# Rescheduling the down-weight rotation through the first turn, moving one SwiGLU step into the last level, and reordering the first group's mixes on TensorE

A Trainium2 kernel in raw Bass, reviewed for correctness before it was run.

## The reference

~~~python
import numpy as np
import jax
import jax.numpy as jnp
def _softmax(x, axis=-1):
    return jax.nn.softmax(x, axis=axis)
def _gelu(x):
    return jax.nn.gelu(x, approximate=True)
def _silu(x):
    return jax.nn.silu(x)
def _sigmoid(x):
    return jax.nn.sigmoid(x)
def _layernorm(x, axis=-1, eps=1e-05):
    m = jnp.mean(x, axis=axis, keepdims=True)
    v = jnp.var(x, axis=axis, keepdims=True)
    return (x - m) / jnp.sqrt(v + eps)
def _scatter_add(tgt, idx, src, axis=0):
    return tgt.at[idx].add(src)
def _segment_sum(src, seg, n):
    return jax.ops.segment_sum(src, seg, n)
kernel_name = 'mk_seq_postln_d1_jaxref_r8_b5137a'
def setup_inputs(seed: int=0):
    np.random.seed(seed)
    _w = jnp.asarray
    def _L0_attn_setup():
        import jax, jax.numpy as jnp
        import numpy as np
        C = 256
        A = 256
        HS = 64
        H = A // HS
        DMIX = 32
        DDEC = 64
        B, T = (2, 256)
        EPS = 1e-05 * 8.0 ** 2
        key = jax.random.key(seed)
        ks = jax.random.split(key, 20)
        n = lambda i, shape, s=0.02: jax.random.normal(ks[i], shape, dtype=jnp.float32) * s
        return dict(hidden=jax.random.normal(ks[0], (B, T, C), dtype=jnp.float32), time_maa_x=n(1, (1, 1, C), 0.5), time_maa_w=n(2, (1, 1, C), 0.5), time_maa_k=n(3, (1, 1, C), 0.5), time_maa_v=n(4, (1, 1, C), 0.5), time_maa_r=n(5, (1, 1, C), 0.5), time_maa_g=n(6, (1, 1, C), 0.5), time_maa_w1=n(7, (C, DMIX * 5)), time_maa_w2=n(8, (5, DMIX, C)), time_decay=n(9, (1, 1, A), 0.5), time_decay_w1=n(10, (C, DDEC)), time_decay_w2=n(11, (DDEC, A)), time_faaaa=n(12, (H, HS), 0.5), W_r=n(13, (A, C)), W_k=n(14, (A, C)), W_v=n(15, (A, C)), W_g=n(16, (A, C)), W_o=n(17, (C, A)), ln_gamma=jnp.ones((C,), jnp.float32), ln_beta=jnp.zeros((C,), jnp.float32))
    _L0_attn_in = _L0_attn_setup()
    def _L0_ffn_setup():
        import jax, jax.numpy as jnp
        import numpy as np
        HIDDEN = 256
        INTER = 1024
        SCALE = 64.0
        def fwht(x):
            orig_shape = x.shape
            n = orig_shape[-1]
            x = x.reshape(-1, n)
            h = 1
            while h < n:
                x = x.reshape(-1, n // (2 * h), 2, h)
                a, b = (x[:, :, 0, :], x[:, :, 1, :])
                x = jnp.stack([a + b, a - b], axis=2).reshape(-1, n)
                h *= 2
            return (x / jnp.sqrt(jnp.asarray(n, x.dtype))).reshape(orig_shape)
        key = jax.random.key(seed)
        ks = jax.random.split(key, 8)
        inp = jax.random.normal(ks[0], (4, 256, HIDDEN), dtype=jnp.float32)
        SU_ug = jnp.where(jax.random.bernoulli(ks[1], 0.5, (HIDDEN,)), 1.0, -1.0).astype(jnp.float32)
        SU_dp = jnp.where(jax.random.bernoulli(ks[2], 0.5, (INTER,)), 1.0, -1.0).astype(jnp.float32)
        Wscale_ug = jax.random.uniform(ks[3], (2 * INTER,), jnp.float32, 0.5, 1.5)
        Wscale_dp = jax.random.uniform(ks[4], (HIDDEN,), jnp.float32, 0.5, 1.5)
        W_up = jax.random.normal(ks[5], (INTER, HIDDEN), dtype=jnp.float32) * 0.02
        W_gate = jax.random.normal(ks[6], (INTER, HIDDEN), dtype=jnp.float32) * 0.02
        W_down = jax.random.normal(ks[7], (HIDDEN, INTER), dtype=jnp.float32) * 0.02
        return {'input': inp, 'SU_ug': SU_ug, 'SU_dp': SU_dp, 'Wscale_ug': Wscale_ug, 'Wscale_dp': Wscale_dp, 'W_up': W_up, 'W_gate': W_gate, 'W_down': W_down}
    _L0_ffn_in = _L0_ffn_setup()
    _d = {'L0_attn_hidden': _L0_attn_in['hidden'], 'L0_attn_time_maa_x': _L0_attn_in['time_maa_x'], 'L0_attn_time_maa_w': _L0_attn_in['time_maa_w'], 'L0_attn_time_maa_k': _L0_attn_in['time_maa_k'], 'L0_attn_time_maa_v': _L0_attn_in['time_maa_v'], 'L0_attn_time_maa_r': _L0_attn_in['time_maa_r'], 'L0_attn_time_maa_g': _L0_attn_in['time_maa_g'], 'L0_attn_time_maa_w1': _L0_attn_in['time_maa_w1'], 'L0_attn_time_maa_w2': _L0_attn_in['time_maa_w2'], 'L0_attn_time_decay': _L0_attn_in['time_decay'], 'L0_attn_time_decay_w1': _L0_attn_in['time_decay_w1'], 'L0_attn_time_decay_w2': _L0_attn_in['time_decay_w2'], 'L0_attn_time_faaaa': _L0_attn_in['time_faaaa'], 'L0_attn_W_r': _L0_attn_in['W_r'], 'L0_attn_W_k': _L0_attn_in['W_k'], 'L0_attn_W_v': _L0_attn_in['W_v'], 'L0_attn_W_g': _L0_attn_in['W_g'], 'L0_attn_W_o': _L0_attn_in['W_o'], 'L0_attn_ln_gamma': _L0_attn_in['ln_gamma'], 'L0_attn_ln_beta': _L0_attn_in['ln_beta'], 'L0_ffn_SU_ug': _L0_ffn_in['SU_ug'], 'L0_ffn_SU_dp': _L0_ffn_in['SU_dp'], 'L0_ffn_Wscale_ug': _L0_ffn_in['Wscale_ug'], 'L0_ffn_Wscale_dp': _L0_ffn_in['Wscale_dp'], 'L0_ffn_W_up': _L0_ffn_in['W_up'], 'L0_ffn_W_gate': _L0_ffn_in['W_gate'], 'L0_ffn_W_down': _L0_ffn_in['W_down']}
    _x0 = _d['L0_attn_hidden']
    _d['L0_attn_hidden'] = jax.random.normal(jax.random.fold_in(jax.random.key(seed), 1), (1, 1024, 256), dtype=_x0.dtype)
    del _x0
    return _d
def reference(L0_attn_hidden, L0_attn_time_maa_x, L0_attn_time_maa_w, L0_attn_time_maa_k, L0_attn_time_maa_v, L0_attn_time_maa_r, L0_attn_time_maa_g, L0_attn_time_maa_w1, L0_attn_time_maa_w2, L0_attn_time_decay, L0_attn_time_decay_w1, L0_attn_time_decay_w2, L0_attn_time_faaaa, L0_attn_W_r, L0_attn_W_k, L0_attn_W_v, L0_attn_W_g, L0_attn_W_o, L0_attn_ln_gamma, L0_attn_ln_beta, L0_ffn_SU_ug, L0_ffn_SU_dp, L0_ffn_Wscale_ug, L0_ffn_Wscale_dp, L0_ffn_W_up, L0_ffn_W_gate, L0_ffn_W_down):
    def _L0_attn_ref(hidden, time_maa_x, time_maa_w, time_maa_k, time_maa_v, time_maa_r, time_maa_g, time_maa_w1, time_maa_w2, time_decay, time_decay_w1, time_decay_w2, time_faaaa, W_r, W_k, W_v, W_g, W_o, ln_gamma, ln_beta):
        import jax, jax.numpy as jnp
        import numpy as np
        C = 256
        A = 256
        HS = 64
        H = A // HS
        DMIX = 32
        DDEC = 64
        B, T = (2, 256)
        EPS = 1e-05 * 8.0 ** 2
        Bq, Tq, Cq = hidden.shape
        shifted = jnp.pad(hidden, ((0, 0), (1, 0), (0, 0)))[:, :-1]
        xx = shifted - hidden
        xxx = hidden + xx * time_maa_x
        z = jnp.tanh(jnp.einsum('btc,cd->btd', xxx, time_maa_w1)).reshape(Bq, Tq, 5, DMIX)
        mix = jnp.einsum('btfd,fdc->fbtc', z, time_maa_w2)
        mw, mk, mv, mr, mg = (mix[0], mix[1], mix[2], mix[3], mix[4])
        xw = hidden + xx * (time_maa_w + mw)
        xk = hidden + xx * (time_maa_k + mk)
        xv = hidden + xx * (time_maa_v + mv)
        xr = hidden + xx * (time_maa_r + mr)
        xg = hidden + xx * (time_maa_g + mg)
        r = jnp.einsum('btc,ac->bta', xr, W_r)
        k = jnp.einsum('btc,ac->bta', xk, W_k)
        v = jnp.einsum('btc,ac->bta', xv, W_v)
        g = jax.nn.silu(jnp.einsum('btc,ac->bta', xg, W_g))
        dd = jnp.einsum('btd,da->bta', jnp.tanh(jnp.einsum('btc,cd->btd', xw, time_decay_w1)), time_decay_w2) + time_decay
        w = jnp.exp(-jnp.exp(dd))
        rh = r.reshape(Bq, Tq, H, HS).transpose(1, 0, 2, 3)
        kh = k.reshape(Bq, Tq, H, HS).transpose(1, 0, 2, 3)
        vh = v.reshape(Bq, Tq, H, HS).transpose(1, 0, 2, 3)
        wh = w.reshape(Bq, Tq, H, HS).transpose(1, 0, 2, 3)
        u = time_faaaa
        def step(S, inputs):
            r_t, k_t, v_t, w_t = inputs
            kv = k_t[..., :, None] * v_t[..., None, :]
            out_t = jnp.einsum('bhn,bhnm->bhm', r_t, u[None, :, :, None] * kv + S)
            S = kv + w_t[..., :, None] * S
            return (S, out_t)
        S0 = jnp.zeros((Bq, H, HS, HS), dtype=hidden.dtype)
        _, outs = jax.lax.scan(step, S0, (rh, kh, vh, wh))
        out = outs.transpose(1, 0, 2, 3)
        mean = out.mean(-1, keepdims=True)
        var = out.var(-1, keepdims=True)
        out = (out - mean) * jax.lax.rsqrt(var + EPS)
        out = out.reshape(Bq, Tq, Cq) * ln_gamma + ln_beta
        out = out * g
        return jnp.einsum('bta,ca->btc', out, W_o)
    def _L0_ffn_ref(input, SU_ug, SU_dp, Wscale_ug, Wscale_dp, W_up, W_gate, W_down):
        import jax, jax.numpy as jnp
        import numpy as np
        HIDDEN = 256
        INTER = 1024
        SCALE = 64.0
        def fwht(x):
            orig_shape = x.shape
            n = orig_shape[-1]
            x = x.reshape(-1, n)
            h = 1
            while h < n:
                x = x.reshape(-1, n // (2 * h), 2, h)
                a, b = (x[:, :, 0, :], x[:, :, 1, :])
                x = jnp.stack([a + b, a - b], axis=2).reshape(-1, n)
                h *= 2
            return (x / jnp.sqrt(jnp.asarray(n, x.dtype))).reshape(orig_shape)
        n = SU_ug.shape[0]
        x = input.reshape(-1, n)
        x = fwht(x * SU_ug) / SCALE
        x_up = x @ W_up.T * (Wscale_ug[:INTER] * SCALE)
        x_gate = x @ W_gate.T * (Wscale_ug[INTER:] * SCALE)
        x = jax.nn.silu(x_gate) * x_up
        x = fwht(x * SU_dp) / SCALE
        x = x @ W_down.T * (Wscale_dp * SCALE)
        return x.reshape(input.shape)
    x = L0_attn_hidden
    x = _layernorm(x + _L0_attn_ref(x, L0_attn_time_maa_x, L0_attn_time_maa_w, L0_attn_time_maa_k, L0_attn_time_maa_v, L0_attn_time_maa_r, L0_attn_time_maa_g, L0_attn_time_maa_w1, L0_attn_time_maa_w2, L0_attn_time_decay, L0_attn_time_decay_w1, L0_attn_time_decay_w2, L0_attn_time_faaaa, L0_attn_W_r, L0_attn_W_k, L0_attn_W_v, L0_attn_W_g, L0_attn_W_o, L0_attn_ln_gamma, L0_attn_ln_beta), axis=-1)
    x = _layernorm(x + _L0_ffn_ref(x, L0_ffn_SU_ug, L0_ffn_SU_dp, L0_ffn_Wscale_ug, L0_ffn_Wscale_dp, L0_ffn_W_up, L0_ffn_W_gate, L0_ffn_W_down), axis=-1)
    return x
_drawn_inputs = setup_inputs
def setup_inputs(seed=0):
    import zlib
    import numpy as np
    out = dict(_drawn_inputs(seed))
    spreads = {'L0_attn_ln_gamma': (1.0, 0.6), 'L0_attn_ln_beta': (0.0, 0.8)}
    factors = {'L0_attn_time_maa_x': 8.0,
     'L0_attn_time_maa_w': 8.0,
     'L0_attn_time_maa_w1': 7.769,
     'L0_attn_time_maa_w2': 7.753,
     'L0_attn_time_decay': 2.755,
     'L0_attn_time_decay_w1': 8.0,
     'L0_attn_time_decay_w2': 8.0,
     'L0_ffn_Wscale_ug': 3.98,
     'L0_ffn_Wscale_dp': 5.539}
    for name, (base, spread) in spreads.items():
        noise = np.random.default_rng([zlib.crc32(name.encode()), seed]).standard_normal(out[name].shape)
        drawn = base * np.exp(spread * noise) if base else spread * noise
        out[name] = jnp.asarray(drawn.astype(out[name].dtype))
    for name, factor in factors.items():
        out[name] = (out[name] * factor).astype(out[name].dtype)
    return out
~~~

## The kernel before

This version passed the check below.

Parts that the change does not touch are left out, as marked.

~~~python
from contextlib import ExitStack
import concourse.bass as bass
from concourse import mybir
F32 = mybir.dt.float32
F32R = mybir.dt.float32r
U32 = mybir.dt.uint32
ACT = mybir.ActivationFunctionType
ALU = mybir.AluOpType
T = 1024
C = 256
P = 128
CH = C // P
HS = 64
HEADS = C // HS
TG = 256
G = T // TG
Q = 128
J = TG // Q
DMIX = 32
DDEC = 64
INTER = 1024
IT = INTER // P
LEVELS = [1, 2, 4, 8, 16, 32, 64]
HALF = Q // 2
FFN_SCALE = 64.0
GN_EPS = 1e-05 * 8.0 ** 2
LN_EPS = 1e-05
VEC = {}
# ... lines 29 to 34 left out
VCOLS = _at
CONST = {}
# ... lines 37 to 40 left out
CCOLS = _at
PART = {"w": 0, "k": 1, "v": 2, "r": 3, "g": 4}
MIXES = ["w", "k", "r", "v", "g"]
Z_BANK = 5
MIX_BANK = {"w": 6, "k": 1, "r": 0, "v": 7, "g": 5}
DEC1_BANK = 6
DEC2_BANK = 0
PROJ_BANK = {"k": 1, "r": 4, "v": 5, "g": 6}
LEVEL_BANK = [3, 4]
DIAG_BANK = 0
KT_BANK = 1
OUT_BANK = 2
STATE_BANK = [0, 4]
NT_BANK = 3
WO_BANK = 2
UG_BANK = [5, 6]
WD_BANK = [2, 7]
FFN_BANK = 7
DOWN_AT = [0, 2, 5]
HB = 4
LAST_BANK = [7, 2]
def wait_last(eng, sem, value):
    if not isinstance(value, int) or value > 0:
        eng.wait_ge(sem, value)
def build(nc, d):
    with ExitStack() as ctx:
        def sb(name, shape, dt=F32):
            return ctx.enter_context(nc.sbuf_tensor(name, shape, dt))
        def sem(name):
            return ctx.enter_context(nc.semaphore(name))
        def moment_tiles(name, n):
            return {k: sb(f"{name}_{k}", [P, n]) for k in ("sum", "diff", "m2", "sq", "mean", "var", "m2n")}
        bank = [ctx.enter_context(nc.psum_tensor(f"bank{i}", [P, 512], F32)) for i in range(8)]
        xT = sb("xT", [P, CH, TG + 1])
# ... lines 75 to 83 left out
        wgate = sb("wgate", [P, CH, INTER])
        wdownT = sb("wdownT", [P, IT, C])
        wdown = sb("wdown", [P, IT, C])
        wsrow = sb("wsrow", [P, C])
        const = sb("const", [P, CCOLS])
        had, had_neg, ident, heads, masks = (const[:, CONST[n][0]:CONST[n][1]] for n in CONST)
# ... lines 90 to 105 left out
        A = sb("A", [P, J * CH, 2, Q])
        kT = sb("kT", [P, J, CH, P])
        S = sb("S", [P, CH, P])
# ... lines 109 to 135 left out
        L = {n: sem(f"load_{n}") for n in ("vec", "w1", "w2", "dw", "W_k", "W_r", "W_v", "W_g", "W_o", "wup",
# ... lines 137 to 223 left out
        def flat(t):
            return t[:].rearrange("p c t -> p (c t)")
        def half(b, c):
            return bank[b][:, c * TG:(c + 1) * TG]
        def halves(b):
# ... lines 229 to 231 left out
        def _(sp):
# ... lines 233 to 235 left out
            for n in "krvg":
                sp.dma_start(proj[n][:], d["W_" + n]).then_inc(L["W_" + n], 16)
            sp.dma_start(wdownT[:], d["wdown"]).then_inc(L["wdown"], 16)
            sp.dma_start(const[:], d["const"]).then_inc(L["const"], 16)
            def load_xT(g):
# ... lines 241 to 248 left out
            load_xT(1)
            sp.dma_start(wsrow[:], d["wsrow"].to_broadcast([P, C])).then_inc(L["wsrow"], 16)
            sp.dma_start(wup[:], d["wup"]).then_inc(L["wup"], 16)
            sp.dma_start(wgate[:], d["wgate"]).then_inc(L["wgate"], 16)
# ... lines 253 to 268 left out
        def _(pool):
# ... lines 270 to 283 left out
            def scale_k(g, n):
                Ln = LEVELS[n]
                pool.wait_ge(level_psum, 7 * g + n + 1)
                if n == 0:
                    pool.wait_ge(w_ready, g + 1)
                else:
                    pool.wait_ge(wprod, 7 * g + n)
                    pool.wait_ge(k_scaled, 7 * g + n)
# ... lines 292 to 302 left out
            def rsqrt2(r):
                pool.wait_ge(var2_ready, r + 1)
                pool.wait_ge(out_ready, r)
                nc.gpsimd.tensor_tensor(rs2[:], m2["var"][:], neghalf[:, 0:J], ALU.pow).then_inc(rs2_ready, 1)
            def split_low(parts, w, high_ready, highs, done, lo=0, hi=None):
                pool.wait_ge(high_ready, highs)
                nc.gpsimd.tensor_tensor(parts[1][:, lo:hi], w[:, lo:hi], parts[0][:, lo:hi].bitcast(F32),
# ... lines 310 to 316 left out
            def turn(g, first=False, last=False):
                for n in range(7):
                    scale_k(g, n)
                    if first and 2 <= n <= 5:
                        mix_add(1, n - 2)
                    elif not first and n >= 2:
                        h_low(g, n - 2)
                if first:
                    split_low(wu, wup, whi_ready, 1, wu_lo_ready)
                    split_low(wd, wdown, wd_hi_ready, 1, wd_lo_ready, 0, 6)
                else:
                    h_low(g, 5)
                    h_low(g, 6)
                    if not last:
                        h_low(g, 7)
                group_rsqrt(g)
                if first:
                    mix_add(1, 4)
                    split_low(wg, wgate, whi_ready, 2, wg_lo_ready)
                    split_low(wd, wdown, wd_hi_ready, 2, wd_lo_ready, 6, IT)
                elif last:
                    h_low(g, 7)
                else:
                    for i in range(5):
                        if i == 4:
                            rsqrt2(g)
                        mix_add(g + 1, i)
                rsqrt1(g)
                if last:
                    rsqrt2(g)
            for i in range(5):
                mix_add(0, i)
            turn(0, first=True)
            with pool.Fori(1, G - 1) as g:
                turn(g)
            turn(G - 1, last=True)
            for it in range(IT):
                h_low(G, it)
            for j in range(J):
                rsqrt2(G + j)
        @block.scalar
        def _(act):
            act.dma_start(vec[:], d["vec"]).then_inc(L["vec"], 16)
            act.dma_start(w2[:], d["w2"]).then_inc(L["w2"], 16)
            act.dma_start(w2g[:], d["w2g"]).then_inc(L["w2"], 16)
            act.dma_start(dw2[:], d["dw2"]).then_inc(L["dw"], 16)
            def z(g):
                act.wait_ge(z_psum, g + 1)
                wait_last(act, mix_psum, 5 * g)
                nc.scalar.activation(zt[:], half(Z_BANK, 0), ACT.Tanh)
                nc.scalar.activation(ztg[:], bank[Z_BANK][0:DMIX, TG:2 * TG], ACT.Tanh).then_inc(z_tanh, 1)
            def decay_tanh(g):
                act.wait_ge(dec1_psum, g + 1)
                wait_last(act, dec2_psum, g)
                nc.scalar.activation(tdec[:], bank[DEC1_BANK][0:DDEC, 0:TG], ACT.Tanh).then_inc(dec1_tanh, 1)
            def k_out(g):
                act.wait_ge(k_psum, g + 1)
# ... lines 374 to 376 left out
            def decay(g):
                act.wait_ge(dec2_psum, g + 1)
                wait_last(act, w_ready, g)
                for c in range(CH):
                    last = nc.scalar.activation(edec[:, c], half(DEC2_BANK, c), ACT.Exp, bias=vcol("decay", c))
                last.then_inc(exp_ready, 1)
                act.wait_ge(exp_ready, g + 1)
# ... lines 384 to 402 left out
            def bonus_out(g):
                act.wait_ge(bonus_psum, g + 1)
                wait_last(act, diag_written, g)
                nc.scalar.copy(bonus[:], bank[DIAG_BANK][:, 0:J * CH * 2].rearrange("p (a e) -> p a e", e=2)).then_inc(
                    bonus_copied, 1)
            def kT_out(g):
                act.wait_ge(kT_psum, g + 1)
                wait_last(act, st_psum, 2 * g)
                nc.scalar.copy(kT[:], bank[KT_BANK][:].rearrange("p (j c n) -> p j c n", j=J, c=CH)).then_inc(kT_ready, 1)
            def affine(g):
                act.wait_ge(nT_psum, g + 1)
                wait_last(act, og_ready, g)
                for c in range(CH):
                    last = nc.scalar.activation(nT[:, c], half(NT_BANK, c), ACT.Identity, bias=vcol("beta", c),
                                                scale=vcol("gamma", c))
                last.then_inc(nT_ready, 1)
            def y_signed(r):
                act.wait_ge(yT_psum, r + 1)
                act.wait_ge(yu_ready, r)
                nc.scalar.activation(ya[:], half(FFN_BANK, 0), ACT.Copy, scale=vcol("su_ug", 0)).then_inc(ya_ready, 1)
            def x_rotated(r):
                act.wait_ge(xh_psum, r + 1)
                act.wait_ge(ug_psum, IT * r)
                s = 1.0 / (C ** 0.5 * FFN_SCALE)
                nc.scalar.mul(xh[0][:, 0], half(FFN_BANK, 0), s)
                nc.scalar.mul(xh[0][:, 1], half(FFN_BANK, 1), -s).then_inc(xh_ready, 1)
            def silu(r, it):
                act.wait_ge(ug_psum, IT * r + it + 1)
                act.wait_ge(h_ready, IT * r + max(it - 1, 0))
                nc.scalar.activation(sg[:, it % 2], half(UG_BANK[it % 2], 1), ACT.Silu,
                                     scale=wsu[:, IT + it:IT + it + 1]).then_inc(silu_ready, 1)
            def split_high(name, parts, w):
                act.wait_ge(L[name], 16)
                nc.scalar.copy(parts[0][:], w[:]).then_inc(whi_ready, 1)
            def wd_high(pairs, lo, hi):
                act.wait_ge(wd_ready, pairs)
                nc.scalar.copy(wd[0][:, lo:hi], wdown[:, lo:hi]).then_inc(wd_hi_ready, 1)
            def h_high(r, it):
                act.wait_ge(h_ready, IT * r + it + 1)
# ... lines 442 to 450 left out
            def turn(g, first=False, last=False):
                if first:
                    bonus_out(0)
                    z(1)
                    split_high("wup", wu, wup)
                    split_high("wgate", wg, wgate)
                else:
                    x_rotated(g)
                    bonus_out(g)
                    silus(g, 0, 5 if last else IT)
                    if last:
                        silus(g, 5, 6)
                kT_out(g)
                if first:
                    decay_tanh(1)
                    wd_high(3, 0, 6)
                    k_out(1)
                    wd_high(4, 6, IT)
                    affine(0)
                    decay(1)
                    r_out(1)
                    v_out(1)
                    g_out(1)
                    y_signed(1)
                elif last:
                    silus(g, 6, 7)
                    silus(g, 7, IT)
                    affine(g)
                    y_signed(g + 1)
                else:
                    z(g + 1)
                    affine(g)
                    decay_tanh(g + 1)
                    k_out(g + 1)
                    decay(g + 1)
                    r_out(g + 1)
                    v_out(g + 1)
                    y_signed(g + 1)
                    g_out(g + 1)
            act.wait_ge(zeroed, 1)
# ... lines 491 to 508 left out
        def _(dve):
            def token_mix(g):
# ... lines 511 to 517 left out
                last.then_inc(xxx_ready, 1)
            def mix(g, i):
                dve.wait_ge(mix_psum, 5 * g + i + 1)
                wait_last(dve, xm_ready, 5 * g + max(i - 1, 0))
                for c in range(CH):
                    last = nc.vector.scalar_tensor_tensor(mixed[:, i % 2, c], half(MIX_BANK[MIXES[i]], c),
                                                          vcol("maa_" + MIXES[i], c), xx[:, c], ALU.add, ALU.mult)
                last.then_inc(mixed_ready, 1)
# ... lines 526 to 533 left out
            def diagonal(g):
# ... lines 535 to 537 left out
                nc.vector.tensor_tensor(A[:].rearrange("p a e t -> p (a e) t"),
                                        ident.rearrange("p (a t) -> p a t", a=1).to_broadcast([P, n, Q]),
                                        bonus[:].rearrange("p a (e t) -> p (a e) t", t=1).to_broadcast([P, n, Q]),
                                        ALU.mult).then_inc(diag_written, 1)
            def level(g, n, between=None):
                Ln = LEVELS[n]
                nb = TG // (2 * Ln)
# ... lines 545 to 567 left out
                nc.vector.copy_predicated(
                    A[:].rearrange("p a e (b h l) -> p (a e) b h l", h=2, l=Ln)[:, :, :, 1],
                    masks[:, m0:m0 + HALF].bitcast(U32).rearrange("p (a b l) -> p a b l", a=1, l=Ln).to_broadcast(
                        [P, m, nbq, Ln]),
                    bank[LEVEL_BANK[n % 2]][:].rearrange("p (a b l) -> p a b l", a=m, l=Ln)).then_inc(A_copied, 1)
            def state(g, j):
                dve.wait_ge(st_psum, 2 * g + j + 1)
# ... lines 575 to 584 left out
            def moments(g, stat, m, n, eps, parts_done, var_ready):
# ... lines 586 to 593 left out
                nc.vector.tensor_tensor(m["var"][:], m["sq"][:], m["m2n"][:], ALU.add).then_inc(var_ready, 1)
                nc.vector.tensor_scalar(m["mean"][:], m["sum"][:], 0.5, None, ALU.mult).then_inc(parts_done, 1)
            heads_out = bank[OUT_BANK][:].rearrange("p (a n) -> p a n", n=HS)
            def per_head(t):
# ... lines 598 to 636 left out
            def norm1(g, a):
# ... lines 638 to 644 left out
                last.then_inc(y_ready, 1)
            def rotate_down(s):
                a, o = ((wdownT, wdown), (wdown, wdownT))[s]
                if s == 0:
                    dve.wait_ge(L["wdown"], 16)
                else:
                    dve.wait_ge(wd_step, 1)
                a, o = (t[:].rearrange("p (b e l) c -> p b e (l c)", e=2, l=2 - s) for t in (a, o))
                nc.vector.tensor_tensor(o[:, :, 0], a[:, :, 0], a[:, :, 1], ALU.add)
                nc.vector.tensor_tensor(o[:, :, 1], a[:, :, 0], a[:, :, 1], ALU.subtract).then_inc(wd_step, 1)
            def scale_down(i):
                if i == 0:
                    dve.wait_ge(L["wsrow"], 16)
                    dve.wait_ge(wd_step, 2)
                dve.wait_ge(wd_psum, i + 1)
                for e in range(2):
                    it = 2 * i + e
                    last = nc.vector.scalar_tensor_tensor(wdown[:, it], half(WD_BANK[i // 3], e), sdu[:, it:it + 1], wsrow[:],
                                                          ALU.mult, ALU.mult)
                last.then_inc(wd_ready, 1)
            def y_butterfly(r):
                dve.wait_ge(ya_ready, r + 1)
                dve.wait_ge(xh_psum, r)
                nc.vector.scalar_tensor_tensor(yu[:, 0], half(FFN_BANK, 1), vcol("su_ug", 1), ya[:], ALU.mult, ALU.add)
                nc.vector.scalar_tensor_tensor(yu[:, 1], half(FFN_BANK, 1), vcol("su_ug", 1), ya[:], ALU.mult,
                                               ALU.subtract).then_inc(yu_ready, 1)
            def x_low(r):
                dve.wait_ge(xh_ready, r + 1)
                dve.wait_ge(ug_psum, IT * r)
                s = 1.0 / (C ** 0.5 * FFN_SCALE)
                for c in range(CH):
                    last = nc.vector.scalar_tensor_tensor(xh[1][:, c], half(FFN_BANK, c), -s if c else s,
                                                          xh[0][:, c].bitcast(F32), ALU.mult, ALU.subtract)
                last.then_inc(xl_ready, 1)
            def swiglu(r, it):
                dve.wait_ge(silu_ready, IT * r + it + 1)
                dve.wait_ge(hl_ready, IT * r + it + 1 - HB)
                nc.vector.scalar_tensor_tensor(h[:, it % HB], half(UG_BANK[it % 2], 0), wsu[:, it:it + 1], sg[:, it % 2],
                                               ALU.mult, ALU.mult).then_inc(h_ready, 1)
            def residual2(r):
# ... lines 685 to 692 left out
                last.then_inc(stat2_done, 1)
                dve.wait_ge(stat2_done, r)
                moments(r - 1, stat2, m2, C, LN_EPS, mv2_done, var2_ready)
            def norm2(r, a, j0=0, j1=J):
                dve.wait_ge(rs2_ready, r + 1)
                dve.wait_ge(mv2_done, 3 * r)
                dve.wait_ge(stored, 16 * min(r, G) if isinstance(r, int) else 16 * r)
                for j in range(j0, j1):
                    last = nc.vector.tensor_scalar(outs[:, j], a[:, j], m2["mean"][:, j:j + 1], rs2[:, j:j + 1],
                                                   ALU.subtract, ALU.mult)
                last.then_inc(out_ready, 1)
            def turn(g, first=False, last=False):
                if not first:
                    x_low(g)
                for n in range(7):
                    level(g, n, (lambda: swiglu(g, n - 1)) if not first and 1 <= n <= 5 else None)
                    if first:
                        if 1 <= n <= 4:
                            mix(1, n - 1)
                        if n in DOWN_AT:
                            scale_down(DOWN_AT.index(n))
                if not first:
                    swiglu(g, 5)
                if not first and not last:
                    swiglu(g, 6)
                    swiglu(g, 7)
                state(g, 0)
                if first:
                    scale_down(3)
                elif last:
                    swiglu(g, 6)
                else:
                    token_mix(g + 1)
                group_norm(g)
                if last:
                    swiglu(g, 7)
                else:
                    state(g, 1)
                    if not first:
                        mix(g + 1, 0)
                group_norm_apply(g)
                if first:
                    mix(1, 4)
                    gate(0)
                elif last:
                    gate(g)
                else:
                    mix(g + 1, 1)
                    residual2(g)
                    mix(g + 1, 2)
                    gate(g)
                    mix(g + 1, 3)
                    moments2(g, res2, res2_ready)
                    mix(g + 1, 4)
                    norm2(g, res2)
                if first or last:
                    moments1(g, halves(WO_BANK))
                    if last:
                        residual2(g)
                    norm1(g, halves(WO_BANK))
                else:
                    residual1(g)
                    norm1(g, res[:])
                if not last:
                    r_u_k(g + 1)
                y_butterfly(g + 1)
            dve.wait_ge(L["vec"], 16)
            nc.vector.tensor_scalar(wsu[:], vec[:, VEC["ws_up"]:VEC["ws_up"] + 2 * IT], FFN_SCALE, None, ALU.mult)
            nc.vector.tensor_scalar(sdu[:], vec[:, VEC["su_dp"]:VEC["su_dp"] + IT],
                                    1.0 / INTER ** 0.5, None, ALU.mult).then_inc(scales_ready, 1)
            dve.wait_ge(scales_ready, 1)
            dve.wait_ge(zeroed, 1)
            token_mix(0)
            for i in range(5):
                mix(0, i)
            rotate_down(0)
            rotate_down(1)
            r_u_k(0)
            token_mix(1)
# ... lines 772 to 778 left out
            for it in range(IT):
                swiglu(G, it)
                if it == 1:
                    norm2(G - 1, res2)
            for j in range(J):
                moments2(G + j, halves(LAST_BANK[j]), dn_psum, j, j + 1)
                norm2(G + j, halves(LAST_BANK[j]), j, j + 1)
        @block.tensor
        def _(pe):
            def loaded(name, count=16):
                pe.wait_ge(L[name], count)
            def keep_warm(n):
                for _ in range(n):
                    nc.tensor.matmul(bank[LEVEL_BANK[0]][:, 0:TG], xm["w"][:, 0, 0:P], xm["w"][:, 0], start=True, stop=True)
            def z(g):
                pe.wait_ge(xxx_ready, g + 1)
                if isinstance(g, int) and g == 1:
                    pe.wait_ge(v_ready, 1)
                elif not isinstance(g, int):
                    pe.wait_ge(h_ready, IT * g)
                for c in range(CH):
                    nc.tensor.matmul(half(Z_BANK, 0), w1[:, c, 0:P], xxx[:, c], start=c == 0, stop=c == CH - 1)
                for c in range(CH):
                    last = nc.tensor.matmul(bank[Z_BANK][0:DMIX, TG:2 * TG], w1[:, c, P:P + DMIX], xxx[:, c],
                                            start=c == 0, stop=c == CH - 1)
                last.then_inc(z_psum, 1)
            def mix(g, i, early=False):
                n = MIXES[i]
                f = PART[n]
# ... lines 808 to 838 left out
            def channels(g, n, done):
# ... lines 840 to 843 left out
                for a in range(CH):
                    for c in range(CH):
                        last = nc.tensor.matmul(half(PROJ_BANK[n], a), proj[n][:, c, a * P:(a + 1) * P], xm[n][:, c],
                                                start=c == 0, stop=c == CH - 1)
                last.then_inc(done, 1)
            def v(g):
                pe.wait_ge(xm_ready, 5 * g + 4)
                pe.wait_ge(mixed_ready, 5 * g + 5)
                for j in range(J):
                    for c in range(CH):
                        last = nc.tensor.matmul(half(PROJ_BANK["v"], j), xm["v"][:, c, j * Q:(j + 1) * Q],
                                                proj["v"][:, c], start=c == 0, stop=c == CH - 1)
                last.then_inc(v_psum, 1)
            def diagonal(g):
                pe.wait_ge(ruk_ready, g + 1)
                pe.wait_ge(w_ready, g + 1)
                for a in range(J * CH):
                    j, c = divmod(a, CH)
                    last = nc.tensor.matmul(bank[DIAG_BANK][:, 2 * a:2 * a + 2], ruk[:, c, j * Q:(j + 1) * Q], heads,
                                            start=True, stop=True)
                last.then_inc(bonus_psum, 1)
            def level(g, n):
                Ln = LEVELS[n]
                if n == 0:
                    pe.wait_ge(k_ready, g + 1)
                    pe.wait_ge(r_ready, g + 1)
                    wait_last(pe, nT_ready, g)
                elif n == 1:
                    pe.wait_ge(q_scaled, 7 * g + 1)
                    pe.wait_ge(k_scaled, 7 * g + 1)
                    pe.wait_ge(ruk_ready, g + 1)
                else:
                    pe.wait_ge(q_scaled, 7 * g + n)
                    pe.wait_ge(k_scaled, 7 * g + n)
                    pe.wait_ge(A_copied, 7 * g + n - 1)
                for a in range(J * CH):
                    j, c = divmod(a, CH)
                    qq = rq[:, c, :, j * Q:(j + 1) * Q].rearrange("p e (b h l) -> p e b h l", h=2, l=Ln)[:, :, :, 1]
                    last = nc.tensor.matmul(
                        bank[LEVEL_BANK[n % 2]][:, a * Q:(a + 1) * Q].rearrange("p (e b l) -> p e b l", e=2, l=Ln),
                        kq[:, c, j * Q:(j + 1) * Q], qq, start=True, stop=True)
                last.then_inc(level_psum, 1)
            def k_transpose(g, first):
                pe.wait_ge(k_scaled, 7 * g + 7)
                if first:
                    pe.wait_ge(mixed_ready, 5 + 2)
                for a in range(J * CH):
                    j, c = divmod(a, CH)
                    last = nc.tensor.transpose(bank[KT_BANK][:, a * P:(a + 1) * P], kq[:, c, j * Q:(j + 1) * Q], ident)
                last.then_inc(kT_psum, 1)
            def chunk(g, j, first):
                if j == 0:
                    if first:
                        pe.wait_ge(wd_ready, 3)
                    pe.wait_ge(A_copied, 7 * g + 7)
                    pe.wait_ge(q_scaled, 7 * g + 7)
                    pe.wait_ge(v_ready, g + 1)
                    wait_last(pe, y_ready, g)
                wait_last(pe, S_ready, 2 * g + j)
                for c in range(CH):
                    at = j * C + c * P
                    for e in range(2):
                        nc.tensor.matmul(bank[OUT_BANK][:, at + e * HS:at + (e + 1) * HS], rq[:, c, e, j * Q:(j + 1) * Q],
                                         S[:, c, e * HS:(e + 1) * HS], start=True, stop=False)
                        last = nc.tensor.matmul(bank[OUT_BANK][:, at + e * HS:at + (e + 1) * HS], A[:, j * CH + c, e],
                                                vs[:, j, c * P + e * HS:c * P + (e + 1) * HS], start=False, stop=True)
                last.then_inc(o_psum, 1)
                if j == 0:
                    pe.wait_ge(kT_ready, g + 1)
# ... lines 913 to 915 left out
                for c in range(CH):
                    last = nc.tensor.matmul(bank[STATE_BANK[j]][:, c * P:(c + 1) * P], kT[:, j, c],
                                            vs[:, j, c * P:(c + 1) * P], start=True, stop=True)
                last.then_inc(st_psum, 1)
            def norm_transpose(g):
                pe.wait_ge(norm_ready, g + 1)
                for c in range(CH):
                    for j in range(J):
                        last = nc.tensor.transpose(bank[NT_BANK][:, c * TG + j * Q:c * TG + (j + 1) * Q],
                                                   norm[:, j, c * P:(c + 1) * P], ident)
                last.then_inc(nT_psum, 1)
            def w_o(g, add_x=False):
                if add_x:
                    pe.wait_ge(norm_ready, g + 1)
                    pe.wait_ge(xtok_loaded, 16 * g + 16)
                    nc.tensor.matmul(bank[WO_BANK][:], ident, flat(xtok), start=True, stop=False)
                pe.wait_ge(og_ready, g + 1)
                for j in range(J):
                    for c in range(CH):
                        last = nc.tensor.matmul(half(WO_BANK, j), og[:, c, j * Q:(j + 1) * Q], proj["o"][:, c],
                                                start=c == 0 and not add_x,
                                                stop=c == CH - 1 and (j == J - 1 or not add_x))
                last.then_inc(wo_psum, 1)
            def rotate_down(i):
                if i == 0:
                    pe.wait_ge(wd_step, 2)
                else:
                    pe.wait_ge(wd_ready, i)
                if i == 3:
                    pe.wait_ge(mixed_ready, 5 + 4)
                for e, m in enumerate((had, had_neg if i >= 2 else had)):
                    t = 4 * e + 2 * (i % 2)
                    last = nc.tensor.matmul(bank[WD_BANK[i // 3]][:], m, wdownT[:, t:t + 2].rearrange("p a c -> p (a c)"),
                                            start=e == 0, stop=e == 1)
                last.then_inc(wd_psum, 1)
            def y_transpose(r, first=False, last=False):
                pe.wait_ge(y_ready, r)
                if first:
                    pe.wait_ge(wd_ready, IT // 2)
                elif not last:
                    pe.wait_ge(mixed_ready, 5 * r + 4)
                pe.wait_ge(res2_ready, r)
                for c in range(CH):
                    for j in range(J):
                        last = nc.tensor.transpose(bank[FFN_BANK][:, c * TG + j * Q:c * TG + (j + 1) * Q],
                                                   y[:, j, c * P:(c + 1) * P], ident)
                last.then_inc(yT_psum, 1)
            def rotate_x(r):
                pe.wait_ge(yu_ready, r + 1)
                nc.tensor.matmul(bank[FFN_BANK][:], had, yu[:].rearrange("p c t -> p (c t)"), start=True,
                                 stop=True).then_inc(xh_psum, 1)
            def up_gate(r, it):
                if it == 0:
                    pe.wait_ge(xl_ready, r + 1)
                if it <= 1 and (not isinstance(r, int) or r < G):
                    pe.wait_ge((v_ready, g_ready)[it], r + 1)
                pe.wait_ge(h_ready, IT * r + max(it - 1, 0))
                b = UG_BANK[it % 2]
                for e, w in enumerate((wu, wg)):
                    terms = [(c, wp, xp) for c in range(CH) for wp, xp in ((1, 0), (0, 1), (0, 0))]
                    for n, (c, wp, xp) in enumerate(terms):
                        last = nc.tensor.matmul(half(b, e), w[wp][:, c, it * P:(it + 1) * P], xh[xp][:, c], start=n == 0,
                                                stop=n == len(terms) - 1)
                last.then_inc(ug_psum, 1)
            def down(r, j, first=0, end=IT, b=FFN_BANK, add_y=False):
                if add_y:
                    nc.tensor.matmul(half(b, j), ident, y[:, j], start=True, stop=False)
                for it in range(first, end):
                    if j == 0:
                        pe.wait_ge(hl_ready, IT * r + it + 1)
                    for hp, wp in ((1, 0), (0, 1), (0, 0)):
                        last = nc.tensor.matmul(half(b, j), hs[hp][:, it, j * Q:(j + 1) * Q], wd[wp][:, it],
                                                start=it == 0 and hp == 1 and not add_y,
                                                stop=it == IT - 1 and hp == wp == 0)
                if end == IT and (j == J - 1 or add_y):
                    last.then_inc(dn_psum, 1)
            def turn(g, first=False, last=False):
                if not first:
                    rotate_x(g)
                diagonal(g)
                for n in range(7):
                    level(g, n)
                    if first:
                        if n == 0:
                            z(1)
                        elif n <= 4:
                            mix(1, n - 1, early=True)
                        elif n == 6:
                            dec1(1)
                        if n in DOWN_AT:
                            rotate_down(DOWN_AT.index(n))
                    elif not last or n <= 4:
                        up_gate(g, n)
                    elif n == 6:
                        up_gate(g, 5)
                if not first and not last:
                    up_gate(g, 7)
                k_transpose(g, first)
                chunk(g, 0, first)
                if first:
                    rotate_down(3)
                    chunk(0, 1, first)
                    channels(1, "k", k_psum)
                    dec2(1)
                    mix(1, 4, early=True)
                    norm_transpose(0)
                    channels(1, "r", r_psum)
                    loaded("W_o")
                    w_o(0, add_x=True)
                    v(1)
                    channels(1, "g", g_psum)
                    keep_warm(2)
                    y_transpose(1, first=True)
                    keep_warm(3)
                elif last:
                    up_gate(g, 6)
                    chunk(g, 1, first)
                    up_gate(g, 7)
                    down(g, 0, 0, 7)
                    norm_transpose(g)
                    down(g, 0, 7)
                    down(g, 1, 0, 3)
                    w_o(g, add_x=True)
                    down(g, 1, 3)
                    keep_warm(4)
                    y_transpose(G, last=True)
                    keep_warm(3)
                else:
                    down(g, 0)
                    chunk(g, 1, first)
                    z(g + 1)
                    down(g, 1, 0, 3)
                    mix(g + 1, 0)
                    down(g, 1, 3, 5)
                    mix(g + 1, 1)
                    down(g, 1, 5)
                    norm_transpose(g)
                    for i in range(2, 5):
                        mix(g + 1, i)
                    dec1(g + 1)
                    channels(g + 1, "k", k_psum)
                    w_o(g)
                    dec2(g + 1)
                    channels(g + 1, "r", r_psum)
                    v(g + 1)
                    y_transpose(g + 1)
                    channels(g + 1, "g", g_psum)
            pe.wait_ge(warm_operand, 1)
            keep_warm(5)
            loaded("w1")
            z(0)
            keep_warm(2)
            loaded("w2", 32)
            for i in range(5):
                mix(0, i)
            loaded("dw", 32)
            dec1(0)
            loaded("W_k")
            channels(0, "k", k_psum)
            dec2(0)
            loaded("W_r")
            channels(0, "r", r_psum)
            loaded("W_v")
            v(0)
            loaded("W_g")
            channels(0, "g", g_psum)
            loaded("const")
            turn(0, first=True)
            pe.wait_ge(wu_lo_ready, 1)
            pe.wait_ge(wg_lo_ready, 1)
            pe.wait_ge(wd_lo_ready, 2)
            with pe.Fori(1, G - 1) as g:
                turn(g)
            turn(G - 1, last=True)
            rotate_x(G)
            keep_warm(3)
            for it in range(IT):
                up_gate(G, it)
            for j in range(J):
                down(G, j, b=LAST_BANK[j], add_y=True)
def _masks(np):
    s = np.arange(Q)[:, None]
    parts = []
    for n in LEVELS:
        t = np.arange(Q)
        t = t[(t // n) % 2 == 1][None, :]
        parts.append((s // (2 * n) == t // (2 * n)) & ((s // n) % 2 == 0))
    return np.concatenate(parts, axis=1).astype(np.float32)
# ... lines 1104 to 1108 left out
def kernel(**inputs):
# ... lines 1110 to 1114 left out
    A_, F_ = "L0_attn_", "L0_ffn_"
# ... lines 1116 to 1138 left out
    d = {k: nc.dram_tensor(f"{k}_dram", v.shape, _mybir.dt.from_np(v.dtype), kind="ExternalInput").ap()
         for k, v in arrays.items()}
    out = nc.dram_tensor("out_dram", (1, T, C), F32, kind="ExternalOutput").ap()
# ... lines 1142 to 1146 left out
~~~

## The change

The change spreads the four rotate/scale steps of the down-projection weights more evenly over the first turn. Two stay beside the levels on bank 2; the other two are now on bank 7, one after the first chunk and one after the gate projection, and the high/low split of the last one moves later to match. In the steady turns one more SwiGLU step runs inside level 6. In the prologue the first decay projection is issued before the last two mixes, with a filler matmul keeping TensorE busy while its operand is prepared.

~~~diff
--- before.py
+++ after.py
@@ -55,9 +55,9 @@
 WO_BANK = 2
 UG_BANK = [5, 6]
 WD_BANK = [2, 7]
 FFN_BANK = 7
-DOWN_AT = [0, 2, 5]
+DOWN_AT = [0, 2]
 HB = 4
 LAST_BANK = [7, 2]
 def wait_last(eng, sem, value):
     if not isinstance(value, int) or value > 0:
@@ -332,17 +332,18 @@
                 group_rsqrt(g)
                 if first:
                     mix_add(1, 4)
                     split_low(wg, wgate, whi_ready, 2, wg_lo_ready)
-                    split_low(wd, wdown, wd_hi_ready, 2, wd_lo_ready, 6, IT)
                 elif last:
                     h_low(g, 7)
                 else:
                     for i in range(5):
                         if i == 4:
                             rsqrt2(g)
                         mix_add(g + 1, i)
                 rsqrt1(g)
+                if first:
+                    split_low(wd, wdown, wd_hi_ready, 2, wd_lo_ready, 6, IT)
                 if last:
                     rsqrt2(g)
             for i in range(5):
                 mix_add(0, i)
@@ -464,15 +465,15 @@
                 if first:
                     decay_tanh(1)
                     wd_high(3, 0, 6)
                     k_out(1)
-                    wd_high(4, 6, IT)
                     affine(0)
                     decay(1)
                     r_out(1)
                     v_out(1)
                     g_out(1)
                     y_signed(1)
+                    wd_high(4, 6, IT)
                 elif last:
                     silus(g, 6, 7)
                     silus(g, 7, IT)
                     affine(g)
@@ -658,9 +659,9 @@
                     dve.wait_ge(wd_step, 2)
                 dve.wait_ge(wd_psum, i + 1)
                 for e in range(2):
                     it = 2 * i + e
-                    last = nc.vector.scalar_tensor_tensor(wdown[:, it], half(WD_BANK[i // 3], e), sdu[:, it:it + 1], wsrow[:],
+                    last = nc.vector.scalar_tensor_tensor(wdown[:, it], half(WD_BANK[i // 2], e), sdu[:, it:it + 1], wsrow[:],
                                                           ALU.mult, ALU.mult)
                 last.then_inc(wd_ready, 1)
             def y_butterfly(r):
                 dve.wait_ge(ya_ready, r + 1)
@@ -704,22 +705,22 @@
             def turn(g, first=False, last=False):
                 if not first:
                     x_low(g)
                 for n in range(7):
-                    level(g, n, (lambda: swiglu(g, n - 1)) if not first and 1 <= n <= 5 else None)
+                    level(g, n, (lambda: swiglu(g, n - 1)) if not first and 1 <= n <= (5 if last else 6) else None)
                     if first:
                         if 1 <= n <= 4:
                             mix(1, n - 1)
                         if n in DOWN_AT:
                             scale_down(DOWN_AT.index(n))
-                if not first:
+                if last:
                     swiglu(g, 5)
-                if not first and not last:
+                elif not first:
                     swiglu(g, 6)
                     swiglu(g, 7)
                 state(g, 0)
                 if first:
-                    scale_down(3)
+                    scale_down(2)
                 elif last:
                     swiglu(g, 6)
                 else:
                     token_mix(g + 1)
@@ -748,8 +749,10 @@
                 if first or last:
                     moments1(g, halves(WO_BANK))
                     if last:
                         residual2(g)
+                    else:
+                        scale_down(3)
                     norm1(g, halves(WO_BANK))
                 else:
                     residual1(g)
                     norm1(g, res[:])
@@ -893,9 +896,9 @@
                 last.then_inc(kT_psum, 1)
             def chunk(g, j, first):
                 if j == 0:
                     if first:
-                        pe.wait_ge(wd_ready, 3)
+                        pe.wait_ge(wd_ready, 2)
                     pe.wait_ge(A_copied, 7 * g + 7)
                     pe.wait_ge(q_scaled, 7 * g + 7)
                     pe.wait_ge(v_ready, g + 1)
                     wait_last(pe, y_ready, g)
@@ -940,13 +943,13 @@
                 if i == 0:
                     pe.wait_ge(wd_step, 2)
                 else:
                     pe.wait_ge(wd_ready, i)
-                if i == 3:
+                if i == 2:
                     pe.wait_ge(mixed_ready, 5 + 4)
                 for e, m in enumerate((had, had_neg if i >= 2 else had)):
                     t = 4 * e + 2 * (i % 2)
-                    last = nc.tensor.matmul(bank[WD_BANK[i // 3]][:], m, wdownT[:, t:t + 2].rearrange("p a c -> p (a c)"),
+                    last = nc.tensor.matmul(bank[WD_BANK[i // 2]][:], m, wdownT[:, t:t + 2].rearrange("p a c -> p (a c)"),
                                             start=e == 0, stop=e == 1)
                 last.then_inc(wd_psum, 1)
             def y_transpose(r, first=False, last=False):
                 pe.wait_ge(y_ready, r)
@@ -1012,9 +1015,9 @@
                     up_gate(g, 7)
                 k_transpose(g, first)
                 chunk(g, 0, first)
                 if first:
-                    rotate_down(3)
+                    rotate_down(2)
                     chunk(0, 1, first)
                     channels(1, "k", k_psum)
                     dec2(1)
                     mix(1, 4, early=True)
@@ -1023,9 +1026,9 @@
                     loaded("W_o")
                     w_o(0, add_x=True)
                     v(1)
                     channels(1, "g", g_psum)
-                    keep_warm(2)
+                    rotate_down(3)
                     y_transpose(1, first=True)
                     keep_warm(3)
                 elif last:
                     up_gate(g, 6)
@@ -1065,12 +1068,15 @@
             loaded("w1")
             z(0)
             keep_warm(2)
             loaded("w2", 32)
-            for i in range(5):
+            for i in range(3):
                 mix(0, i)
+            keep_warm(1)
             loaded("dw", 32)
             dec1(0)
+            mix(0, 3)
+            mix(0, 4)
             loaded("W_k")
             channels(0, "k", k_psum)
             dec2(0)
             loaded("W_r")
~~~

## The check

The check is the build for the chip, then a run in the instruction-level simulator with its race detector on. The run must end, and the outputs must be finite and agree with the reference within bounds. The ways it can end:

A. it passes
B. a data race: two accesses to the same memory (SBUF, PSUM or DRAM) that nothing orders, a PSUM bank conflict among them
C. a semaphore race: a wait that different increments can meet, or an increment or clear that is not ordered with a wait and can change what the wait sees
D. deadlock or hang: instructions wait on each other for ever, whether the build finds the cycle, the simulator stops, or the run times out
E. NaN or inf turns up in an output or on the way
F. wrong values: finite, but they differ from the reference by more than the check allows
G. a read of memory that was never written or still holds another tile's data, or an access out of bounds
H. the build refuses the kernel: no space, an operand or instruction that the hardware rules do not allow, or a check of the builder such as low-precision accumulation
I. the chip stops the program with an error

## The review, before the run

**Bank 2 and bank 7 (safe).**
- `WD_BANK[i // 2]` puts i = 0, 1 in bank 2 and i = 2, 3 in bank 7.
- `chunk(0, 0)` reuses bank 2 after `pe.wait_ge(wd_ready, 2)`, which covers both of its `scale_down` reads.
- Bank 7 last held the "v" mix. `rotate_down(2)` waits for `mixed_ready` 9, which is mix(1, 3).
- `rotate_down(3)` waits for `wd_ready` 3, so `scale_down(2)` has finished reading. `y_transpose(1, first=True)` waits for `wd_ready` 4.
- Tile indices and signs still depend on `i` alone, so the values are unchanged.

**Deadlock in turn 0 (none found).**
- `scale_down(2)` follows `state(0, 0)`. It needs `rotate_down(2)`, which PE issues right after `chunk(0, 0)`.
- ACT's `wd_high(3, 0, 6)` comes after `kT_out`, so `chunk` is not held by it. Pool's first wd split then precedes `group_rsqrt(0)`, whose input comes later on DVE.
- `scale_down(3)` follows `moments1(0)`. It needs `rotate_down(3)`, which PE reaches after `channels(1, "g")`. That needs `mix_add(1, 4)`, issued on Pool before `rsqrt1(0)`.
- `wd_high(4, 6, IT)` now follows `y_signed(1)`, which depends on `norm1(0)` and so on `rsqrt1(0)`. The second wd split was moved behind `rsqrt1`, so there is no cycle.
- PE enters the loop only after `wd_lo_ready` 2.

**SwiGLU in level 6 (safe).**
- Steady turns run steps 0–5 inside the levels, then 6 and 7. The last turn keeps 0–4, then 5. Each step runs once.
- Step 5 needs `up_gate(g, 5)`, which PE issues before `level(g, 6)`, and `hl_ready` 8g+2, which Pool gives during scale 3.
- `up_gate(g, 7)`, the next writer of bank 6, waits for `h_ready` 8g+6. The lambda runs inside its own iteration, so `n` is right. The elided body of `level` must call `between` at n = 6.

**Prologue order (no cycle).** `dec1(0)` needs only the "w" part: in turn 0, `dec1(1)` is already issued before mix(1, 4). Moving mix(0, 3) and mix(0, 4) behind it leaves the `mix_psum` order intact.

**The new `keep_warm(1)` deserves the least trust.** It is not a neutral filler. It executes `nc.tensor.matmul(bank[LEVEL_BANK[0]][:, 0:TG], xm["w"][:, 0, 0:P], xm["w"][:, 0], ...)`, so it reads `xm["w"]` as both operands.
- The older prologue calls, `keep_warm(5)` and `keep_warm(2)`, precede mix(0, 0) on PE. Pool's write of `xm["w"]` in `mix_add(0, 0)` lies behind them through `mix_psum` ≥ 1, DVE `mix(0, 0)` and `mixed_ready` ≥ 1. Those reads are ordered before the write.
- The new call follows mix(0, 2). Pool needs only mix(0, 0) to be released, so its write may start before, during or after this read.
- PE takes its `xm_ready` dependence for "w" in `dec1(0)`, issued after `keep_warm(1)` and `loaded("dw", 32)`.
- The elided waits of PE `mix` can hardly help. DVE first waits for `xm_ready` ≥ 1 in `mix(0, 2)`, so only `mixed_ready` ≥ 3 would carry the fact to PE. That value cannot arrive before PE's own mix(0, 2). A direct `xm_ready` wait would have no purpose there, since mixes read `w2` and `zt`.
- Pool's group-0 write has no earlier consumer to wait for beyond the initial warm-up.

This leaves a PE read and a Pool write of the same SBUF bytes with no edge in either direction. The filler's result in bank 3 is discarded, so the output would stay correct, but the race detector judges the accesses. Later `keep_warm` calls are safe: they follow `dec1` of the same group and precede the next group's mix 0.

**Numerics and shapes.** No arithmetic, dtype or shape changes.

Chances: A 9%, B 84%, C 1%, D 3%, E 0.5%, F 1%, G 1%, H 0.5%, I 0%.

Forecast: B

## The result

The version failed with a data race.

~~~text
RaceCondition: Single-core race (core 0)
WRITE(x_w) without proper synchronization with prior op READ(x_w) which is PE instruction #18, but this WRITE is only synchronized with PE instructions through #13.
Prior Instruction I-1457 :  PE Matmult out=[dt.float32@bank3_set:[[512, 128], [1, 256]]] in=[dt.float32@x_w_set:[[512, 128], [1, 256]], dt.float32@x_w_set:[[512, 128], [1, 128]]] start_tensor_calc=True stop_tensor_calc=True tile_size=(128, 128) tile_position=(0, 0) 
Current Instruction I-122 :  PL TensorTensor wait:S[mixed_ready]>=1 out=[dt.float32@x_w_set:[[512, 128], [1, 512]]] in=[dt.float32@mixed_set:[[1024, 128], [1, 512]], dt.float32@xT_set+1:[[514, 128], [257, 2], [1, 256]]] op=AluOpType.add  update:S[xm_ready]++1
~~~

## The repair

A later version passed the same check. Against the failing version:

~~~diff
--- before.py
+++ after.py
@@ -1065,19 +1065,18 @@
                     channels(g + 1, "g", g_psum)
             pe.wait_ge(warm_operand, 1)
             keep_warm(5)
             loaded("w1")
             z(0)
             keep_warm(2)
             loaded("w2", 32)
             for i in range(3):
                 mix(0, i)
-            keep_warm(1)
             loaded("dw", 32)
             dec1(0)
             mix(0, 3)
             mix(0, 4)
             loaded("W_k")
             channels(0, "k", k_psum)
             dec2(0)
             loaded("W_r")
             channels(0, "r", r_psum)
~~~

## Why

**The fault.** The new `keep_warm(1)` after the first three prologue mixes is the cause. Its body is `nc.tensor.matmul(bank[LEVEL_BANK[0]][:, 0:TG], xm["w"][:, 0, 0:P], xm["w"][:, 0], start=True, stop=True)`. It reads `xm["w"]` as stationary and moving operand, and by then Pool may already be writing that buffer.

**Matching the message.**
- The prior instruction is a PE matmul into `bank3_set` with 256 columns, whose two inputs are `x_w_set`, 256 and 128 columns wide. `LEVEL_BANK[0]` is 3, TG is 256 and P is 128, so it is a `keep_warm` matmul. `dec1(0)` also belongs to the "w" part, but its output goes to bank 6.
- The current instruction is a Pool add of `mixed` and `xT` into `x_w`, with `wait:S[mixed_ready]>=1` and `update:S[xm_ready]++1`. That is `mix_add(0, 0)`.

**Counting PE matmuls from 1.** `keep_warm(5)` is 1–5. `z(0)` is 6–9, two matmuls for each of its two outputs. `keep_warm(2)` is 10–11. The body of PE `mix` is left out. With two matmuls per mix, one for each channel half, mix(0, 0) is 12–13, mix(0, 1) is 14–15, mix(0, 2) is 16–17, and the new filler is 18. Both reported numbers fit: the unprotected read is #18, and the writer is synchronized through #13, the last matmul of mix(0, 0).

**The chain.** PE's mix(0, 0) raises `mix_psum`. DVE's mix(0, 0) waits with `dve.wait_ge(mix_psum, 5 * g + i + 1)`, that is 1, and then raises `mixed_ready` to 1. Pool waits for that and writes `x_w`. This chain puts Pool behind PE #13 and everything before it, so the seven older prologue fillers are safe from this write. It says nothing about PE #14 onward. In the other direction, PE has nothing shown that makes #18 wait for `xm_ready`. Neither access is ordered with the other.

**The repair.** Its only change is to delete `keep_warm(1)`. That removes the unordered read itself, so it cures the race and does not merely silence the checker. The rest of the failing version stands in the passing one: `dec1(0)` ahead of mix(0, 3) and mix(0, 4), `DOWN_AT`, `WD_BANK[i // 2]`, the later wd splits, and the SwiGLU step in level 6. The passing run therefore clears all of these under this check.

**Another repair, not run.** `pe.wait_ge(xm_ready, 1)` before `keep_warm(1)` would order the read after Pool's write. It should not deadlock, because mix(0, 0) comes earlier on PE. It would, however, make the filler wait for real work.

**Not settled.** The waits inside the omitted PE `mix` and `dec1` are not visible. The two-matmuls-per-mix figure is inferred from the fit of both numbers.

## On a chip

By the code, the results would probably be unharmed: the filler's product in bank 3 is discarded, since level 0 later writes all four column blocks of that bank with `start=True`. The SBUF page of the Trainium skill gives TensorE its own SBUF ports, apart from the pair GpSimd shares with VectorE, so the overlap should not stall either engine. No chip run is shown.

## The review in hindsight

The review was right, on the fault and on the letter. The deciding step was to treat the filler as a real access: "It is not a neutral filler", reading `xm["w"]` as both operands. It then asked of each prologue filler call whether Pool's write in `mix_add(0, 0)` lay behind it, and found the dividing line at mix(0, 0), whose last matmul is, by the count above, the #13 of the message.

It also weighed the escapes left by omitted lines. By the lines shown, an indirect `xm_ready` edge would have to reach PE through `mixed_ready` ≥ 3, and that value cannot arrive before PE's own mix(0, 2). A direct `xm_ready` wait inside PE `mix` it could only call purposeless, since those lines are not printed. Its clearing of the bank 7 moves, the wd splits and the level 6 SwiGLU was borne out by the later passing version, which keeps them all.

## What to carry to other kernels

A warm-up or filler instruction is a real reader of its operands, even when its result is thrown away. When such a call is added or moved, find the writes to each operand before and after it, and the other accesses to its output, and check that a semaphore chain, an explicit drain between two accesses of one engine or, between two matmuls on TensorE here, engine order separates each from the call at its new place. Earlier calls of the same helper prove nothing: a chain that starts at the completion of one instruction, on an engine that completes its instructions in order, covers that instruction and those before it, not those after it.
